# A second adapter landing buffer for row tile 1 placed over later storage, with reordered opening schedules for the gather queue, the split lanes and the tensor engine

A Trainium2 kernel in raw Bass, reviewed for correctness before it was run.

## The reference

~~~python
import numpy as np
import jax
import jax.numpy as jnp
def _softmax(x, axis=-1):
    return jax.nn.softmax(x, axis=axis)
def _gelu(x):
    return jax.nn.gelu(x, approximate=True)
def _silu(x):
    return jax.nn.silu(x)
def _sigmoid(x):
    return jax.nn.sigmoid(x)
def _layernorm(x, axis=-1, eps=1e-05):
    m = jnp.mean(x, axis=axis, keepdims=True)
    v = jnp.var(x, axis=axis, keepdims=True)
    return (x - m) / jnp.sqrt(v + eps)
def _scatter_add(tgt, idx, src, axis=0):
    return tgt.at[idx].add(src)
def _segment_sum(src, seg, n):
    return jax.ops.segment_sum(src, seg, n)
kernel_name = 'mk_cond_resid_d4_seqx_r8_13f0e5'
def setup_inputs(seed: int=0):
    np.random.seed(seed)
    _w = jnp.asarray
    def _rec_inputs():
        import jax
        import jax.numpy as jnp
        _rk = jax.random.key(seed)
        x = 7.22e-05 + 1 * jax.random.normal(jax.random.fold_in(_rk, 1), (64, 32, 512), jnp.float32)
        _lenS = 32 - jax.random.randint(jax.random.fold_in(_rk, 7), (64,), 0, max(1, 32 // 4) + 1, jnp.int32)
        _lenS2 = 32 - jax.random.randint(jax.random.fold_in(_rk, 8), (64,), 0, max(1, 32 // 4) + 1, jnp.int32)
        itok_B_2_6 = jax.random.randint(jax.random.fold_in(_rk, 11), (64,), 2, 7, jnp.int32)
        itok_B_0_15 = jax.random.randint(jax.random.fold_in(_rk, 12), (64,), 0, 16, jnp.int32)
        itok_B_0_7 = jax.random.randint(jax.random.fold_in(_rk, 13), (64,), 0, 8, jnp.int32)
        return (x, itok_B_2_6, itok_B_0_15, itok_B_0_7)
    x, itok_B_2_6, itok_B_0_15, itok_B_0_7 = _rec_inputs()
    def _L0_cond_setup():
        import jax, jax.numpy as jnp
        import numpy as np
        B, N, H, F = (4, 64, 512, 1376)
        L, R, RANK = (1, 16, 16)
        SCALE = 0.5
        key = jax.random.key(seed)
        ks = jax.random.split(key, 12)
        nrm = lambda k, shape, fan: jax.random.normal(k, shape, jnp.float32) * fan ** (-0.5)
        inp = {'x': jax.random.normal(ks[0], (B, N, H), jnp.float32), 'W_gate': nrm(ks[1], (F, H), H), 'W_up': nrm(ks[2], (F, H), H), 'W_down': nrm(ks[3], (H, F), F), 'A_gate': nrm(ks[4], (L, R, RANK, H), H), 'B_gate': nrm(ks[5], (L, R, F, RANK), RANK), 'A_up': nrm(ks[6], (L, R, RANK, H), H), 'B_up': nrm(ks[7], (L, R, F, RANK), RANK), 'A_down': nrm(ks[8], (L, R, RANK, F), F), 'B_down': nrm(ks[9], (L, R, H, RANK), RANK), 'lora_indices': jax.random.randint(ks[10], (B,), 0, R), 'layer_idx': 0}
        return inp
    _L0_cond_all = _L0_cond_setup()
    _L0_cond_in = {k: v for k, v in _L0_cond_all.items() if k in ('W_gate', 'W_up', 'W_down', 'A_gate', 'B_gate', 'A_up', 'B_up', 'A_down', 'B_down')}
    del _L0_cond_all
    def _L1_cond_setup():
        import jax, jax.numpy as jnp
        import numpy as np
        B, C, T = (64, 32, 512)
        S, D = (16, 32)
        key = jax.random.key(seed)
        k1, k2, k3 = jax.random.split(key, 3)
        x = jax.random.normal(k1, (B, C, T), dtype=jnp.float32)
        condition = jax.random.randint(k2, (B,), 0, S, dtype=jnp.int64)
        bound = float(np.sqrt(6.0 / C))
        weights = jax.random.uniform(k3, (S, C, D), dtype=jnp.float32, minval=-bound, maxval=bound)
        return {'x': x, 'condition': condition, 'weights': weights}
    _L1_cond_all = _L1_cond_setup()
    _L1_cond_in = {k: v for k, v in _L1_cond_all.items() if k in ('weights',)}
    del _L1_cond_all
    def _L2_cond_setup():
        import jax, jax.numpy as jnp
        import numpy as np
        TOP_K = 2
        LANG_BIAS = 5.0
        SCALING = 32.0 / 16.0
        LANGUAGE_PAD_ID = -1
        key = jax.random.key(seed)
        ks = jax.random.split(key, 6)
        B, T, D, O, E, R = (4, 256, 512, 512, 8, 16)
        x = jax.random.normal(ks[0], (B, T, D), dtype=jnp.float32)
        language_ids = jax.random.randint(ks[1], (B,), 0, E).astype(jnp.int64)
        W = jax.random.normal(ks[2], (O, D), dtype=jnp.float32) * (1.0 / np.sqrt(D))
        Wr = jax.random.normal(ks[3], (E, D), dtype=jnp.float32) * (1.0 / np.sqrt(D))
        A = jax.random.normal(ks[4], (E, R, D), dtype=jnp.float32) * (1.0 / np.sqrt(D))
        Bm = jax.random.normal(ks[5], (O, R), dtype=jnp.float32) * 0.0
        Bm = jnp.broadcast_to(Bm, (E, O, R)) + jax.random.normal(ks[5], (E, O, R), dtype=jnp.float32) * 0.02
        return {'x': x, 'language_ids': language_ids, 'W': W, 'Wr': Wr, 'A': A, 'B': Bm}
    _L2_cond_all = _L2_cond_setup()
    _L2_cond_in = {k: v for k, v in _L2_cond_all.items() if k in ('W', 'Wr', 'A', 'B')}
    del _L2_cond_all
    def _L3_cond_setup():
        import jax, jax.numpy as jnp
        import numpy as np
        NUM_CONDITIONS = 16
        IN_CH = 32
        OUT_CH = 32
        B = 64
        T = 512
        key = jax.random.key(seed)
        k_x, k_w, k_c = jax.random.split(key, 3)
        x = jax.random.normal(k_x, (B, IN_CH, T), dtype=jnp.float32)
        bound = float(np.sqrt(6.0 / IN_CH))
        weights = jax.random.uniform(k_w, (NUM_CONDITIONS, IN_CH, OUT_CH), dtype=jnp.float32, minval=-bound, maxval=bound)
        condition = jax.random.randint(k_c, (B,), 0, NUM_CONDITIONS, dtype=jnp.int64)
        return {'x': x, 'weights': weights, 'condition': condition}
    _L3_cond_all = _L3_cond_setup()
    _L3_cond_in = {k: v for k, v in _L3_cond_all.items() if k in ('weights',)}
    del _L3_cond_all
    return {'x': x, 'itok_B_2_6': itok_B_2_6, 'itok_B_0_15': itok_B_0_15, 'itok_B_0_7': itok_B_0_7, 'L0_cond_W_gate': _L0_cond_in['W_gate'], 'L0_cond_W_up': _L0_cond_in['W_up'], 'L0_cond_W_down': _L0_cond_in['W_down'], 'L0_cond_A_gate': _L0_cond_in['A_gate'], 'L0_cond_B_gate': _L0_cond_in['B_gate'], 'L0_cond_A_up': _L0_cond_in['A_up'], 'L0_cond_B_up': _L0_cond_in['B_up'], 'L0_cond_A_down': _L0_cond_in['A_down'], 'L0_cond_B_down': _L0_cond_in['B_down'], 'L1_cond_weights': _L1_cond_in['weights'], 'L2_cond_W': _L2_cond_in['W'], 'L2_cond_Wr': _L2_cond_in['Wr'], 'L2_cond_A': _L2_cond_in['A'], 'L2_cond_B': _L2_cond_in['B'], 'L3_cond_weights': _L3_cond_in['weights']}
def reference(x, itok_B_2_6, itok_B_0_15, itok_B_0_7, L0_cond_W_gate, L0_cond_W_up, L0_cond_W_down, L0_cond_A_gate, L0_cond_B_gate, L0_cond_A_up, L0_cond_B_up, L0_cond_A_down, L0_cond_B_down, L1_cond_weights, L2_cond_W, L2_cond_Wr, L2_cond_A, L2_cond_B, L3_cond_weights):
    import jax
    import jax.numpy as jnp
    def _L0_cond_ref(x, W_gate, W_up, W_down, A_gate, B_gate, A_up, B_up, A_down, B_down, lora_indices, layer_idx):
        import jax, jax.numpy as jnp
        import numpy as np
        B, N, H, F = (4, 64, 512, 1376)
        L, R, RANK = (1, 16, 16)
        SCALE = 0.5
        def lora_add(base, inp, A, B):
            Ab = A[layer_idx][lora_indices]
            Bb = B[layer_idx][lora_indices]
            t = jnp.einsum('bri,bni->bnr', Ab, inp)
            return base + jnp.einsum('bor,bnr->bno', Bb, t) * SCALE
        gate = lora_add(jnp.einsum('bnh,fh->bnf', x, W_gate), x, A_gate, B_gate)
        up = lora_add(jnp.einsum('bnh,fh->bnf', x, W_up), x, A_up, B_up)
        act = jax.nn.silu(gate) * up
        down = lora_add(jnp.einsum('bnf,hf->bnh', act, W_down), act, A_down, B_down)
        return down
    def _L1_cond_ref(x, condition, weights):
        import jax, jax.numpy as jnp
        import numpy as np
        B, C, T = (64, 32, 512)
        S, D = (16, 32)
        W = weights[condition]
        return jnp.einsum('bct,bcd->bdt', x, W)
    def _L2_cond_ref(x, language_ids, W, Wr, A, B):
        import jax, jax.numpy as jnp
        import numpy as np
        TOP_K = 2
        LANG_BIAS = 5.0
        SCALING = 32.0 / 16.0
        LANGUAGE_PAD_ID = -1
        base = jnp.einsum('btd,od->bto', x, W)
        E = Wr.shape[0]
        logits = jnp.einsum('btd,ed->bte', x.astype(jnp.float32), Wr.astype(jnp.float32))
        expert_targets = language_ids
        valid = expert_targets >= 0
        tgt = jnp.where(valid, expert_targets, 0)
        bias = jax.nn.one_hot(tgt, E, dtype=logits.dtype) * LANG_BIAS
        bias = jnp.where(valid[:, None], bias, 0.0)
        logits = logits + bias[:, None, :]
        topw, topi = jax.lax.top_k(logits, TOP_K)
        weights = jax.nn.softmax(topw, axis=-1)
        gates = jnp.sum(jax.nn.one_hot(topi, E, dtype=weights.dtype) * weights[..., None], axis=-2)
        gates = gates.astype(x.dtype)
        h = jnp.einsum('btd,erd->bter', x, A)
        lora_out = jnp.einsum('bter,bte,eor->bto', h, gates, B)
        return base + SCALING * lora_out
    def _L3_cond_ref(x, weights, condition):
        import jax, jax.numpy as jnp
        import numpy as np
        NUM_CONDITIONS = 16
        IN_CH = 32
        OUT_CH = 32
        B = 64
        T = 512
        W = weights[condition]
        return jnp.einsum('bct,bcd->bdt', x, W)
    x = x + _L0_cond_ref(x, L0_cond_W_gate, L0_cond_W_up, L0_cond_W_down, L0_cond_A_gate, L0_cond_B_gate, L0_cond_A_up, L0_cond_B_up, L0_cond_A_down, L0_cond_B_down, itok_B_2_6, 0)
    x = x + _L1_cond_ref(x, itok_B_0_15, L1_cond_weights)
    x = x + _L2_cond_ref(x, itok_B_0_7, L2_cond_W, L2_cond_Wr, L2_cond_A, L2_cond_B)
    x = x + _L3_cond_ref(x, L3_cond_weights, itok_B_0_15)
    return x
_drawn_inputs = setup_inputs
def setup_inputs(seed=0):
    import zlib
    import numpy as np
    out = dict(_drawn_inputs(seed))
    spreads = {}
    factors = {}
    for name, (base, spread) in spreads.items():
        noise = np.random.default_rng([zlib.crc32(name.encode()), seed]).standard_normal(out[name].shape)
        drawn = base * np.exp(spread * noise) if base else spread * noise
        out[name] = jnp.asarray(drawn.astype(out[name].dtype))
    for name, factor in factors.items():
        out[name] = (out[name] * factor).astype(out[name].dtype)
    return out
~~~

## The kernel before

This version passed the check below.

Parts that the change does not touch are left out, as marked.

~~~python
from contextlib import ExitStack
import numpy as np
import concourse.bass as bass
from concourse import mybir
F32 = mybir.dt.float32
F32R = mybir.dt.float32r
I32 = mybir.dt.int32
U32 = mybir.dt.uint32
ALU = mybir.AluOpType
ACT = mybir.ActivationFunctionType
AX_X = mybir.AxisListType.X
P = 128
BATCHES, CH, H = 64, 32, 512
F = 1376
RANK = 16
ADAPTERS = 16
CONDS = 16
EXPERTS = 8
LORA_SCALE = 0.5
LANG_BIAS = 5.0
SCALING = 2.0
ROWS = BATCHES * CH
HC = H // P
NT = ROWS // P
TB = P // CH
TR = TB * RANK
FC = -(-F // P)
CHUNKS = [(1024, F), (0, 512), (512, 1024)]
NC = len(CHUNKS)
STEPS = NT * NC
AW = 2 * TR
GATE0 = CHUNKS[0][1] - CHUNKS[0][0]
GATE0_PITCH = AW + GATE0 + AW
HALF = H // 2
AD_HALF = TR // 2
D_COLS = HALF + AD_HALF
A_GU = HC * 2 * RANK
A_WORDS = A_GU + FC * RANK
W13_FIRST = 8
BD = 6
H_HALF = EXPERTS * RANK // 2
# ... lines 42 to 49 left out
WD_ORDER = [f for n in range(NC) for f in pieces_of(n)]
CONST_COLS = {}
def const_array():
    p = np.arange(P)
    blocks = {
        "ident": np.eye(P),
        "scale_ch": LORA_SCALE * (p[:, None] // CH == np.arange(TB)[None, :]),
        "is_rank": p[:, None] // RANK % TB == np.arange(TB)[None, :],
        "is_ch": p[:, None] // CH == np.arange(TB)[None, :],
        "row_rank": (p % RANK)[:, None],
        "row_ch": (p % CH)[:, None],
        "row": p[:, None],
# ... lines 62 to 68 left out
CONSTS = const_array()
ORDER = [(0, 0), (0, 1), (1, 0), (0, 2), (1, 1), (1, 2)] + [(i, n) for i in range(2, NT) for n in range(NC)]
FREE = 6
def step_of(i, n):
    return ORDER.index((i, n))
def slot(s):
    return (0, 1, 2, 0, 1, 0)[s] if s < FREE else (s + 1) % 2
def slot_before(s):
    return max((k for k in range(s) if slot(k) == slot(s)), default=None)
def down_no(s):
    i, n = ORDER[s]
# ... lines 80 to 82 left out
def x_pieces(i):
    return [(0, HC // 2), (HC // 2, HC)] if i == 0 else [(0, HC)]
def wgu_items(n, m):
    return [("wgu", n, m, c) for c in range(HC)]
def wd_items(n):
    return [("wd", f) for f in pieces_of(n)]
def first_items():
    w = wgu_items(0, 0)
    return [("x", 0, 0), w[0], w[1], ("x", 0, 1), w[2], w[3]] + wgu_items(0, 1) + [("x", 1, 0)]
def plain_loads(s):
    if s < 0:
        return (first_items() + wgu_items(1, 0) + wgu_items(1, 1) + wgu_items(2, 0) + wd_items(0) + wgu_items(2, 1)
                + wd_items(1) + wd_items(2))
    if s == 4:
        return [("x", 2, 0)]
    i, n = ORDER[s]
    return [("x", i + 1, 0)] if n == 0 and 2 <= i < NT - 1 else []
def a_items(i):
    return [("a", i, b) for b in range(TB)]
def pool_jobs(s):
    if s < FREE:
        return {-1: a_items(0) + [("b", 0), ("b", 1)],
                0: a_items(1) + [("b", 2)],
                1: [("b", 3)] + wd_items(0) + [("bd", 0)],
                2: wd_items(1) + [("b", 4)] + a_items(2),
                3: [("b", 5)] + wd_items(2),
                4: [("b", 6)],
                5: [("bd", 1)]}[s]
    i, n = ORDER[s]
    out = []
    if s + 1 < STEPS:
        out.append(("b", s + 1))
    if n < 2 and i + 1 < NT:
        out += [("a", i + 1, b) for b in range(n * TB // 2, (n + 1) * TB // 2)]
    if n == 2:
        out.append(("bd", i))
    if 0 <= s - W13_FIRST < NT:
        out.append(("w13", s - W13_FIRST))
    return out
def lane_jobs(s):
    if s <= FREE:
        w2u = wgu_items(2, 1)
        return {-1: first_items() + [("at", 0)],
                0: wgu_items(1, 0) + [("tm", 0), ("b", 0), ("t", 0), ("adt", 0)] + wgu_items(1, 1)
                + [("b", 1), ("gate", 0)],
                1: wgu_items(2, 0) + wd_items(0) + [("gate", 1), ("at", 1), ("act", 0), w2u[0], w2u[1], ("tm", 1),
                                                    w2u[2], w2u[3]],
                2: [("b", 2), ("t", 1), ("b", 3), ("gate", 2), ("adt", 1)],
                3: [("gate", 3)] + wd_items(1) + [("act", 1), ("b", 4)],
                4: [("gate", 4), ("bd", 0), ("act", 2)] + wd_items(2) + [("b", 5), ("x", 2, 0)],
                5: [("tdm", 0), ("td", 0), ("act", 3), ("x1", 0), ("at", 2), ("gate", 5), ("b", 6)],
                6: [("act", 4), ("tm", 2), ("act", 5), ("t", 2), ("adt", 2), ("bd", 1), ("tdm", 1), ("gate", 6),
                    ("b", 7)]}[s]
    i, n = divmod(s, NC)
    jobs = []
    if n == 0:
        if i < NT:
            jobs.append(("tm", i))
        jobs.append(("act", s - 1))
        if i < NT:
            jobs += [("t", i), ("bd", i - 1), ("tdm", i - 1), ("gate", s), ("b", s + 1)]
        else:
            jobs += [("bd", i - 1), ("tdm", i - 1), ("td", i - 1), ("x1", i - 1)]
    elif n == 1:
        jobs += [("td", i - 1), ("act", s - 1), ("x1", i - 1)]
        if i + 1 < NT:
            jobs.append(("x", i + 1, 0))
        jobs += [("gate", s), ("b", s + 1)]
    else:
        jobs.append(("act", s - 1))
        if i + 1 < NT:
            jobs.append(("at", i + 1))
        jobs.append(("gate", s))
        if i + 1 < NT:
            jobs += [("b", s + 1), ("adt", i + 1)]
    return jobs
NO_SPLIT = ("gate", "tm", "tdm", "x1")
def bass_conditioned_residual_chain(nc, x_t, x_rows, it_lora, it_cond, it_lang, wgu, wd, a_all, b_d,
# ... lines 161 to 165 left out
    with ExitStack() as ctx:
        def sb(name, shape, dt=F32, stack=ctx):
            return stack.enter_context(nc.sbuf_tensor(name, [P, *shape], dt))
        def ps(name, shape, stack=ctx):
            return stack.enter_context(nc.psum_tensor(name, [P, *shape], F32))
        def sb_raw(name, shape, stack=ctx):
            with nc.sbuf_tensor(name + "_raw", [P, *shape], F32) as raw:
                pass
            return sb(name, shape, F32R, stack), raw
        def sem(name):
            return ctx.enter_context(nc.semaphore(name))
# ... lines 177 to 179 left out
        warm = sb("warm", [1])
        idx_batch = sb("idx_batch", [BATCHES], U32)
        idx_rank = sb("idx_rank", [NT], U32)
        idx_ch = sb("idx_ch", [NT], U32)
        w13_raw = sb("w13_raw", [NT, 2 * CH])
        x_scratch = nc.dram_tensor("x_after_l0", [ROWS, H], F32, kind="Internal").ap()
        def const(name):
            a, b = CONST_COLS[name]
            return const_sb[:, a:b]
        ident = const("ident")
        mem_a = ExitStack()
        a_raw = sb("a_raw", [TB, A_WORDS], F32, mem_a)
        xt0, xt0_raw = sb_raw("xt0", [2, HC, P], mem_a)
        wg0_sb, wg0_raw = sb_raw("wg0_sb", [2, HC, GATE0_PITCH], mem_a)
        wu0_sb, wu0_raw = sb_raw("wu0_sb", [2, HC, GATE0], mem_a)
        w1_sb, w1_raw = sb_raw("w1_sb", [2, 2, HC, width(1)], mem_a)
        w2_sb, w2_raw = sb_raw("w2_sb", [2, 2, HC, width(2)], mem_a)
        xt1, xt1_raw = sb_raw("xt1", [2, HC, P], mem_a)
        xt, xt_raw = (xt0, xt1), (xt0_raw, xt1_raw)
        wd_sb, wd_raw = sb_raw("wd_sb", [FC, 2, 2, AD_HALF + HALF + AD_HALF], mem_a)
        act = sb("act", [2, H], F32, mem_a)
        act_hl = sb("act_hl", [2, 2, HC, P], F32R, mem_a)
        b_sel, b_raw = sb_raw("b_sel", [2, 2, 2 * H], mem_a)
        t_m = sb("t_m", [2, 2, TR], F32, mem_a)
        t_hl = sb("t_hl", [2, 2, P], F32R, mem_a)
        picked = t_m[:, 0, 0, :]
        td = sb("td", [2, TR], F32, mem_a)
        td_hl = sb("td_hl", [P], F32R, mem_a)
        bd_hl, bd_hl_raw = sb_raw("bd_hl", [2, H], mem_a)
        x_res = sb("x_res", [2, H], F32, mem_a)
        mem_a.close()
        banks_a = ExitStack()
        gu_ps = {i: [ps(f"gu_ps{i}_{m}", [H], banks_a) for m in range(2)] for i in (1, 0)}
        down_ps = ps("down_ps", [2, H], banks_a)
        act_t = ps("act_t", [HC, P], banks_a)
        t_ps = ps("t_ps", [HC, P], banks_a)
        banks_a.close()
        x1 = sb("x1", [2, H])
        route = sb("route", [2, 64])
        w2ra_hl, w2ra_raw = sb_raw("w2ra_hl", [2, HC, L2_COLS])
        x2 = sb("x2", [3, H])
        bd_raw = sb("bd_raw", [2, 2, P])
        lang5 = sb("lang5", [NT, EXPERTS])
# ... lines 223 to 237 left out
        def pieces(t):
            return [(0, H)] if t < NT - 1 else [(0, HALF), (HALF, H)]
        def l3_of(t, n):
            a, b = pieces(t)[n]
            return (l3_ps if t < NT - 1 else (l1_ps, hgt_ps)[n])[:, a:b]
        def halves(v, a, b):
            return v[:, a:b].rearrange("p (j n) -> p j n", n=HALF)
        def base_of(t, a, b):
            return l2_ps[t % 2][:, a // HALF:b // HALF, 0:HALF]
        def logits_of(t):
            at = L2_WIDTH[0]
            return l2_ps[t % 2][:, 1, at:at + EXPERTS]
        def h_of(t):
            return l2_ps[t % 2][:, :, HALF:HALF + H_HALF].rearrange("p j (e r) -> p j e r", r=RANK)
        s_const = sem("s_const")
        s_const2 = sem("s_const2")
        s_warm = sem("s_warm")
        s_idx = sem("s_idx")
        s_wgu_in = [[[sem(f"s_wgu_in{n}_{m}_{c}") for c in range(HC)] for m in range(2)] for n in range(NC)]
        s_wd_in = [sem(f"s_wd_in{f}") for f in range(FC)]
        s_x0_in = [sem(f"s_x0_in{h}") for h in range(2)]
        s_xt_in = [sem(f"s_xt_in{i}") for i in range(2)]
        s_a_in = sem("s_a_in")
        s_b_in = [sem(f"s_b_in{i}") for i in range(2)]
        s_bd_in = sem("s_bd_in")
        s_xin = [sem(f"s_xin{i}") for i in range(2)]
        s_xout = [sem(f"s_xout{i}") for i in range(2)]
        s_tx = sem("s_tx")
        s_tm = sem("s_tm")
        s_tt = sem("s_tt")
        s_gu = sem("s_gu")
        s_silu = sem("s_silu")
        s_mul = sem("s_mul")
        s_actt = sem("s_actt")
        s_hi = sem("s_hi")
        s_wdlo = sem("s_wdlo")
        s_lo = sem("s_lo")
        s_d = sem("s_d")
        s_tdm = sem("s_tdm")
        s_tdt = sem("s_tdt")
        s_dl = sem("s_dl")
        s_x1 = sem("s_x1")
        s_w = [sem(f"s_w{c}") for c in range(HC + 1)]
        s_w13 = sem("s_w13")
        s_x1in = [sem(f"s_x1in{i}") for i in range(2)]
# ... lines 283 to 311 left out
        def wgu_parts(n, m, c):
            if n == 0 and m == 0:
                own = slice(AW, AW + GATE0)
                return wg0_raw[:, 1, c, own], wg0_sb[:, 0, c, own], wg0_sb[:, 1, c, own]
            if n == 0:
                return wu0_raw[:, 1, c, :], wu0_sb[:, 0, c, :], wu0_sb[:, 1, c, :]
            w, raw = ((w1_sb, w1_raw), (w2_sb, w2_raw))[n - 1]
            return raw[:, m, 1, c, :], w[:, m, 0, c, :], w[:, m, 1, c, :]
        def gate_moving(i, n, c):
            if n or i < 2:
# ... lines 322 to 324 left out
        def a_slot(i):
            return slice(0, AW) if i % 2 == 0 else slice(AW + GATE0, GATE0_PITCH)
        def bank(s, m):
            return gu_ps[slot(s)][m][:] if slot(s) < 2 else down_ps[:, m, :]
        def gate_of(s):
            i, n = ORDER[s]
            at = AW if n == 0 and i % 2 == 0 else 0
            return bank(s, 0)[:, at:at + width(n)]
        def up_of(s):
            return bank(s, 1)[:, 0:width(ORDER[s][1])]
        def t_of(i):
            at = 0 if i % 2 == 0 else GATE0
            return bank(step_of(i, 0), 0)[:, at:at + AW]
        def act_of(s):
            w = width(ORDER[s][1])
            return act[:, slot(s), 0:w] if slot(s) < 2 else x_res[:, 1, 0:w]
        def base_cols(i):
            at = (1 - i % 2) * AD_HALF
# ... lines 343 to 346 left out
        def parts(job):
# ... lines 348 to 358 left out
            if kind == "b":
                k, w = job[1] % 2, 2 * width(ORDER[job[1]][1])
                return b_raw[:, k, 1, 0:w], b_sel[:, k, 0, 0:w], b_sel[:, k, 1, 0:w]
            if kind == "bd":
                return bd_hl_raw[:, 1, :], bd_hl[:, 0, :], bd_hl[:, 1, :]
            raise ValueError(kind)
        def landing(it):
            kind = it[0]
            if kind == "wgu":
                return s_wgu_in[it[1]][it[2]][it[3]], 16
            if kind == "wd":
                return s_wd_in[it[1]], 16
            if kind == "x":
                return (s_x0_in[it[2]], 16) if it[1] == 0 else (s_xt_in[it[1] % 2], 16 * ((it[1] + 1) // 2))
            if kind == "b":
                return s_b_in[it[1] % 2], 16 * (it[1] // 2 + 1)
            if kind == "bd":
                return s_bd_in, 16 * (it[1] + 1)
            raise ValueError(kind)
        def a_of(job):
            kind, i = job
            if kind == "at":
                return [(a_raw[:, :, 0:A_GU].rearrange("p b (c w) -> p c b w", c=HC),
                         *[wg0_sb[:, part, :, a_slot(i)].rearrange("p c (b w) -> p c b w", b=TB)
                           for part in range(2)])]
            out = []
            for half in range(2):
                first = half * TB // 2
                cols = slice(0, AD_HALF) if i % 2 == 0 else slice(AD_HALF + HALF, 2 * AD_HALF + HALF)
                out.append((a_raw[:, first:first + TB // 2, A_GU:].rearrange("p b (c r) -> p c b r", r=RANK),
                            *[wd_sb[:, :, part, half, cols].rearrange("p c (b r) -> p c b r", r=RANK)
                              for part in range(2)]))
            return out
        def w2_parts(n):
            if n < HC:
                return w2ra_raw[:, 1, n, :], w2ra_hl[:, 0, n, :], w2ra_hl[:, 1, n, :]
            return b2_raw[:, 1, :], b2_hl[:, 0, :], b2_hl[:, 1, :]
        def s_lo_of(job):
            return lo_no[job]
        def chunk_done(n):
            return STEPS - NC + n + 1
        block = ctx.enter_context(nc.Block())
        @block.sync
        def _(sp):
            def store_tile(i):
                sp.wait_ge(s_x1, i + 1)
                sp.dma_start(x_scratch[i * P:(i + 1) * P, :], x_res[:, i % 2, :]).then_inc(s_xout[i % 2], 16)
            def load(it):
                kind = it[0]
                dst = parts(it)[0]
                if kind == "wgu":
                    _, n, m, c = it
                    at = 2 * HC * CHUNKS_AT[n] + (m * HC + c) * width(n)
                    src = wgu[:, at:at + width(n)]
                elif kind == "wd":
                    src = wd[it[1] * P:it[1] * P + cw(it[1]), :].rearrange("p (j n) -> p j n", n=HALF)
                else:
                    _, i, h = it
                    if i >= 2:
                        sp.wait_ge(s_gu, gu_done(i - 2))
                    a, b = x_pieces(i)[h]
                    src = x_t[:, i, a * P:b * P].rearrange("p (c n) -> p c n", n=P)
                sp.dma_start(dst, src).then_inc(landing(it)[0], 16)
            def load_tile(t):
                sp.wait_ge(s_xout[t % 2], 16 * (t // 2 + 1))
# ... lines 424 to 427 left out
            for s in range(-1, STEPS):
# ... lines 429 to 433 left out
                if s == STEPS - 3:
                    sp.wait_ge(s_lo, s_lo_of(("adt", NT - 1)))
                    load_tile(0)
                    load_tile(1)
# ... lines 438 to 461 left out
                if t < NT:
                    load_tile(t)
                if t >= 5:
                    u = t - 5
                    for n, (a, b) in enumerate(pieces(u)):
                        sp.wait_ge(s_y, u + n + 1)
                        sp.dma_start(out[u * P:(u + 1) * P, a:b], y[:, u % 2, a:b]).then_inc(s_out[u % 2], 16)
            for i in range(2):
                sp.wait_ge(s_out[i], 16 * sum(len(pieces(t)) for t in range(i, NT, 2)))
        @block.gpsimd
        def _(pool):
            def gather(dst, table, idx, s):
                nc.gpsimd.indirect_dma_start(
                    out=dst, out_offset=None, in_=table,
                    in_offset=bass.IndirectOffsetOnAxis(ap=idx, axis=0)).then_inc(s, 16)
            def gather_item(it):
                kind = it[0]
                if kind == "a":
                    _, i, b = it
                    if b == 0 and i == 0:
                        pool.wait_ge(s_idx, IDX_BATCH)
                    elif b == 0:
                        pool.wait_ge(s_lo, s_lo_of(("adt", i - 1)))
                    at = i * TB + b
                    gather(a_raw[:, b, :], a_all, idx_batch[:, at:at + 1], s_a_in)
                elif kind == "b":
                    s = it[1]
                    if s == 0:
                        pool.wait_ge(s_idx, IDX_RANK)
                    if s >= 2:
                        pool.wait_ge(s_gu, s - 1)
                    i, n = ORDER[s]
                    gather(parts(it)[0], b_gu[n], idx_rank[:, i:i + 1], landing(it)[0])
                elif kind == "bd":
                    i = it[1]
                    if i >= 1:
                        pool.wait_ge(s_dl, i)
                    gather(parts(it)[0], b_d, idx_rank[:, i:i + 1], landing(it)[0])
                else:
                    t = it[1]
                    if t == 0:
                        pool.wait_ge(s_idx, N_IDX)
                    gather(w13_raw[:, t, :], w13, idx_ch[:, t:t + 1], s_w13)
            def block_diagonals(t):
                if t >= 2:
                    pool.wait_ge(s_bdlo, t - 1)
                if t == 0:
                    pool.wait_ge(s_gu, chunk_done(0))
                    pool.wait_ge(s_w13, 16 * NT)
                for m in range(2):
                    ins = pool.tensor_tensor(
                        bd_raw[:, t % 2, m, :].rearrange("p (b d) -> p b d", b=TB),
                        w13_raw[:, t, m * CH:(m + 1) * CH].unsqueeze(1).to_broadcast([P, TB, CH]),
                        const("is_ch").unsqueeze(2).to_broadcast([P, TB, CH]), ALU.mult)
                ins.then_inc(s_bd, 1)
            def lows(t):
                pool.wait_ge(s_bdhi, t + 1)
                pool.tensor_tensor(bd13_hl[:, t % BD, 1, :, :], bd_raw[:, t % 2, :, :],
                                   bd13_hl[:, t % BD, 0, :, :].bitcast(F32), ALU.subtract).then_inc(s_bdlo, 1)
                pool.wait_ge(s_x1hi, t + 1)
                pool.tensor_tensor(x1_hl[:, t % 2, 1, :], x1[:, t % 2, :],
                                   x1_hl[:, t % 2, 0, :].bitcast(F32), ALU.subtract).then_inc(s_x1lo, 1)
            def low_x3(t):
                pool.wait_ge(s_x3hi, t + 1)
                pool.tensor_tensor(x3_hl[:, t % 2, 1, :], x3[:, t % 3, :],
                                   x3_hl[:, t % 2, 0, :].bitcast(F32), ALU.subtract).then_inc(s_x3lo, 1)
            for s in range(-1, STEPS):
                for job in pool_jobs(s):
                    if job[0] == "wd":
                        raw, h, l = parts(job)
                        pool.wait_ge(s_hi, hi_no[job])
                        pool.tensor_tensor(l, raw, h.bitcast(F32), ALU.subtract).then_inc(s_wdlo, 1)
                    else:
                        gather_item(job)
                if s == STEPS - 2:
# ... lines 537 to 551 left out
        def _(sc):
# ... lines 553 to 557 left out
            def hi_all(operands):
                for raw, h, _ in operands:
                    ins = sc.copy(h, raw)
                ins.then_inc(s_hi, 1)
            def job_hi(job):
                kind = job[0]
                if kind in ("x1", "tm", "tdm"):
                    return
                if kind == "gate":
                    s = job[1]
                    sc.wait_ge(s_gu, s + 1)
                    if slot_before(s) is not None:
                        sc.wait_ge(s_actt, down_no(slot_before(s)) + 1)
                    sc.activation(act_of(s), gate_of(s), ACT.Silu).then_inc(s_silu, 1)
                elif kind == "act":
                    d = job[1]
                    sc.wait_ge(s_actt, d + 1)
                    if d >= 2:
                        sc.wait_ge(s_d, d - 1)
                    for k, j0, j1 in act_blocks(d):
                        ins = sc.copy(act_hl[0:k, d % 2, 0, j0:j1, :], act_t[0:k, j0:j1, :])
                    ins.then_inc(s_hi, 1)
                elif kind == "at":
                    sc.wait_ge(s_a_in, 16 * TB * (job[1] + 1))
                    hi_all(a_of(job))
                elif kind == "adt":
                    i = job[1]
                    if i >= 2:
                        sc.wait_ge(s_d, (i - 1) * NC)
                    hi_all(a_of(job))
                elif kind == "t":
                    i = job[1]
                    sc.wait_ge(s_tt, i + 1)
                    if i >= 2:
                        sc.wait_ge(s_gu, gu_done(i - 2))
                    hi(t_hl[:, i % 2, :, :], t_ps[:, 0:2, :])
                elif kind == "td":
                    i = job[1]
                    sc.wait_ge(s_tdt, i + 1)
                    if i >= 1:
                        sc.wait_ge(s_dl, i)
                    hi(td_hl[:], t_ps[:, 2, :])
                else:
                    landed, value = landing(job)
                    sc.wait_ge(landed, value)
                    raw, h, _ = parts(job)
                    hi(h, raw)
            def high_x2t(t):
                sc.wait_ge(s_x2t, t + 1)
# ... lines 607 to 634 left out
            def high_w2(n):
                sc.wait_ge(s_w[n], 16)
                raw, h, _ = w2_parts(n)
                sc.copy(h, raw).then_inc(s_whi, 1)
            for s in range(-1, STEPS + 1):
                for job in lane_jobs(s):
                    if job == ("gate", STEPS - 1):
                        highs(1)
                    if job == ("td", NT - 1):
# ... lines 644 to 667 left out
        def _(ve):
# ... lines 669 to 679 left out
            def batch_indices():
                ve.wait_ge(s_const, 32)
                step(ve.tensor_scalar(idx_batch[:], itok[:, 0, :], float(P), const("row"), ALU.mult, ALU.add))
                assert sub[0] == IDX_BATCH
            def rank_indices():
                pick(0, "is_rank", TB)
                step(ve.tensor_scalar(idx_rank[:], sel[:, 0, :], float(RANK), const("row_rank"),
                                      ALU.mult, ALU.add))
                assert sub[0] == IDX_RANK
            def tile_indices():
                ve.wait_ge(s_const2, 32)
                pick(1, "is_ch", TB)
                step(ve.tensor_scalar(idx_ch[:], sel[:, 1, :], float(CH), const("row_ch"), ALU.mult, ALU.add))
                pick(2, "is_ch", TB)
                assert sub[0] == N_IDX
            def lo(out_, raw, high):
                return ve.tensor_tensor(out_, raw, high.bitcast(F32), ALU.subtract)
            def mask_t(i):
# ... lines 698 to 718 left out
            def job_lo(job):
# ... lines 720 to 754 left out
                else:
                    raw, h, l = parts(job)
                    ins = lo(l, raw, h)
                ins.then_inc(s_lo, 1)
            def add_x2(t):
                ve.wait_ge(s_l1, t + 1)
# ... lines 761 to 786 left out
            def route_gates(t):
# ... lines 788 to 798 left out
                ve.tensor_tensor(hg[:, t % 2, :].rearrange("p (j e r) -> p j e r", j=2, r=RANK), h_of(t),
                                 g0.rearrange("p (j e) -> p j e", j=2).unsqueeze(3).to_broadcast(
                                     [P, 2, EXPERTS // 2, RANK]), ALU.mult).then_inc(s_hg, 1)
            def low_hgt(t):
                ve.wait_ge(s_hgthi, t + 1)
# ... lines 804 to 828 left out
            def low_w2(n):
                ve.wait_ge(s_whi, n + 1)
                raw, h, l = w2_parts(n)
                lo(l, raw, h).then_inc(s_wlo, 1)
            for s in range(-1, STEPS + 1):
                for job in lane_jobs(s):
# ... lines 835 to 882 left out
        def _(pe):
# ... lines 884 to 892 left out
            def x_a(i):
                pe.wait_ge(s_lo, s_lo_of(("at", i)))
                for c in range(HC):
                    mm = product(t_of(i), x_of(i, c), [wg0_sb[:, part, c, a_slot(i)] for part in range(2)], False, False)
                mm.then_inc(s_tx, 1)
            def gate(s, c0, c1):
                i, n = ORDER[s]
                out_ = gate_of(s) if n or i < 2 else bank(s, 0)[:, 0:AW + GATE0]
                if c0 == 0 and slot_before(s) is not None:
                    pe.wait_ge(s_mul, slot_before(s) + 1)
                if c0 == 0 and n == 0 and i >= 1:
                    pe.wait_ge(s_lo, s_lo_of(("x", i, 0)))
                if c0 == 0 and n == 0 and i >= 2:
                    pe.wait_ge(s_lo, s_lo_of(("at", i)))
                for c in range(c0, c1):
                    if i == 0:
                        pe.wait_ge(s_lo, s_lo_of(("wgu", n, 0, c)))
                        if n == 0 and c % 2 == 0:
                            pe.wait_ge(s_lo, s_lo_of(("x", 0, c // 2)))
                    mm = product(out_, x_of(i, c), gate_moving(i, n, c), c == 0, False)
                if n == 0 and i >= 2 and c1 == HC:
                    mm.then_inc(s_tx, 1)
            def up(s, c0, c1):
                i, n = ORDER[s]
                for c in range(c0, c1):
                    if i == 0:
                        pe.wait_ge(s_lo, s_lo_of(("wgu", n, 1, c)))
                    product(up_of(s), x_of(i, c), wgu_parts(n, 1, c)[1:], c == 0, False)
            def transpose_t(i):
# ... lines 922 to 925 left out
            def adapters(s):
                i, n = ORDER[s]
                w = width(n)
                pe.wait_ge(s_lo, s_lo_of(("b", s)))
                if n == 0:
                    pe.wait_ge(s_lo, s_lo_of(("t", i)))
                for m in range(2):
                    mm = stacked((gate_of, up_of)[m](s), t_hl[:, i % 2, m, :],
                                 [b_sel[:, s % 2, part, m * w:(m + 1) * w] for part in range(2)])
                mm.then_inc(s_gu, 1)
            def transpose_act(d):
# ... lines 937 to 939 left out
                if d >= 1:
                    pe.wait_ge(s_lo, s_lo_of(("act", d - 1)))
                for j, f in enumerate(pieces_of(n)):
                    w = cw(f)
                    mm = pe.transpose(act_t[0:w, j, :], act_of(s)[:, j * P:j * P + w], ident)
                mm.then_inc(s_actt, 1)
            def down(d):
                i, n = divmod(d, NC)
                pe.wait_ge(s_lo, s_lo_of(("act", d)))
                if d == 0:
                    pe.wait_ge(s_mul, step_of(1, 0) + 1)
                if n == 0:
                    pe.wait_ge(s_lo, s_lo_of(("adt", i)))
                    if i >= 1:
                        pe.wait_ge(s_x1, i)
                at = i % 2 * AD_HALF
                for j, f in enumerate(pieces_of(n)):
# ... lines 957 to 960 left out
                    for half in range(2):
                        mm = product(down_ps[:, half, 0:D_COLS], a_hl,
                                     [wd_sb[0:w, f, part, half, at:at + D_COLS] for part in range(2)],
                                     n == 0 and j == 0, False)
                mm.then_inc(s_d, 1)
            def transpose_td(i):
                pe.wait_ge(s_tdm, i + 1)
                pe.transpose(t_ps[:, 2, :], td[:].rearrange("p d n -> p (d n)"), ident).then_inc(s_tdt, 1)
            def down_adapters(i):
                pe.wait_ge(s_lo, max(s_lo_of(("td", i)), s_lo_of(("bd", i))))
                for half in range(2):
                    cols = slice(half * HALF, (half + 1) * HALF)
# ... lines 973 to 977 left out
            def l1(t):
                pe.wait_ge(s_x1lo, t + 1)
                if t == 0:
                    pe.wait_ge(s_mul, STEPS - 1)
                else:
                    pe.wait_ge(s_x2, t)
                mix(l1_ps[:], t, 0, x1_hl).then_inc(s_l1, 1)
# ... lines 985 to 991 left out
            def l2_base(t, half, c0=0, c1=HC):
# ... lines 993 to 1001 left out
                for c in range(c0, c1):
                    if t == 0 and half == 1:
                        pe.wait_ge(s_wlo, c + 1)
                    x_hl = x2t_hl[:, t % 2, 0, c, :], x2t_hl[:, t % 2, 1, c, :]
# ... lines 1006 to 1025 left out
            def l3(t):
                if t == NT - 1:
                    pe.wait_ge(s_x2, NT)
                    pe.wait_ge(s_hgtlo, NT)
                elif t >= 1:
                    pe.wait_ge(s_y, t)
                for n, (a, b) in enumerate(pieces(t)):
                    pe.wait_ge(s_x3lo, t + n + 1)
                    mix(l3_of(t, n), t, 1, x3_hl[:, :, :, a:b]).then_inc(s_l3, 1)
            def whole(part, s):
                part(s, 0, HC)
            whole(gate, 0)
            whole(up, 0)
            whole(gate, 2)
            whole(up, 2)
            x_a(0)
            gate(1, 0, HC // 2)
            transpose_t(0)
            gate(1, HC // 2, HC)
            adapters(0)
            whole(up, 1)
            adapters(1)
            whole(gate, 3)
            x_a(1)
            transpose_act(0)
            up(3, 0, HC // 2)
            transpose_t(1)
            up(3, HC // 2, HC)
            adapters(2)
            adapters(3)
            down(0)
            whole(gate, 4)
            transpose_act(1)
            whole(up, 4)
            adapters(4)
            down(1)
            transpose_act(2)
            gate(5, 0, HC // 2)
            down(2)
            gate(5, HC // 2, HC)
            transpose_td(0)
            transpose_act(3)
            up(5, 0, HC // 2)
            down_adapters(0)
            up(5, HC // 2, HC)
            adapters(5)
            down(3)
            transpose_act(4)
            whole(gate, 6)
            down(4)
            transpose_act(5)
            whole(up, 6)
            transpose_t(2)
            down(5)
            adapters(6)
            for s in range(FREE + 1, STEPS):
                i, n = ORDER[s]
                gate(s, 0, HC // 2)
                if n == 1:
                    transpose_td(i - 1)
                gate(s, HC // 2, HC)
                transpose_act(s - 1)
                up(s, 0, HC // 2)
                if n == 1:
                    down_adapters(i - 1)
                if s == STEPS - 1:
                    l1(0)
                up(s, HC // 2, HC)
                if n == 0:
                    transpose_t(i)
                else:
                    adapters(s)
                if s == STEPS - 1:
# ... lines 1099 to 1129 left out
IDX_BATCH = 1
IDX_RANK = IDX_BATCH + 3
N_IDX = IDX_RANK + 3 + 2
CHUNKS_AT = [sum(width(k) for k in range(n)) for n in range(NC)]
# ... lines 1134 to 1137 left out
def kernel(**inputs):
    import concourse.bacc as bacc
    from concourse.bass_utils import run_bass_kernel_spmd
    a = {k: np.asarray(v) for k, v in inputs.items()}
    def chunk_t(w, n):
        return w.T[:, CHUNKS[n][0]:CHUNKS[n][1]].reshape(HC, P, -1).transpose(1, 0, 2).reshape(P, -1)
    rows = a["x"].reshape(ROWS, H)
    ab = ADAPTERS * RANK
    b_gate, b_up = (a[f"L0_cond_B_{k}"][0].transpose(0, 2, 1).reshape(ab, F) for k in ("gate", "up"))
    a_down = np.zeros((ADAPTERS, RANK, FC * P), np.float32)
    a_down[:, :, :F] = a["L0_cond_A_down"][0]
    a_gu = np.stack([a[f"L0_cond_A_{k}"][0].reshape(ADAPTERS, RANK, HC, P) for k in ("gate", "up")], axis=1)
    a_all = np.concatenate([a_gu.transpose(0, 4, 3, 1, 2).reshape(ADAPTERS * P, -1),
                            a_down.reshape(ADAPTERS, RANK, FC, P).transpose(0, 3, 2, 1).reshape(ADAPTERS * P, -1)],
                           axis=1)
    a_l2 = a["L2_cond_A"].reshape(EXPERTS * RANK, H)
    arrays = {
        "x_t": rows.T.reshape(HC, P, NT, P).transpose(1, 2, 0, 3).reshape(P, NT, HC * P),
        "x_rows": rows,
        "it_lora": a["itok_B_2_6"], "it_cond": a["itok_B_0_15"], "it_lang": a["itok_B_0_7"],
        "wgu": np.concatenate([chunk_t(a[f"L0_cond_W_{k}"], n) for n in range(NC) for k in ("gate", "up")], axis=1),
        "wd": a["L0_cond_W_down"].T,
        "a_all": a_all,
        "b_d": a["L0_cond_B_down"][0].transpose(0, 2, 1).reshape(ab, H),
        "w13": np.concatenate([a["L1_cond_weights"], a["L3_cond_weights"]], axis=2).reshape(CONDS * CH, 2 * CH),
        "w2ra_t": np.concatenate([a["L2_cond_W"][:HALF], a_l2[:H_HALF], a["L2_cond_W"][HALF:], a_l2[H_HALF:],
                                  a["L2_cond_Wr"]]).T,
        "b2": a["L2_cond_B"].transpose(0, 2, 1).reshape(EXPERTS * RANK, H),
        "consts": CONSTS,
    }
# ... lines 1168 to 1171 left out
    args = [nc.dram_tensor(k, v.shape, mybir.dt.from_np(v.dtype), kind="ExternalInput").ap()
            for k, v in arrays.items()]
    args.append(nc.dram_tensor("out", (ROWS, H), F32, kind="ExternalOutput").ap())
# ... lines 1175 to 1178 left out
~~~

## The change

The opening of the first layer is shortened by gathering the LoRA A rows of row tile 1 early, into their own buffer `a_raw1`, so they need not wait for tile 0's rows to be consumed. The buffer costs no extra SBUF because it takes the space of `act_hl`, which is filled only once the first activations are transposed. A separate semaphore `s_a1_in` counts its gathers. The lane jobs, pool jobs and tensor-engine order for the first steps are rearranged so that `at 1`, `tm 1`, `t 1` and `adt 1` run earlier.

~~~diff
--- before.py
+++ after.py
@@ -100,13 +100,13 @@
 def a_items(i):
     return [("a", i, b) for b in range(TB)]
 def pool_jobs(s):
     if s < FREE:
-        return {-1: a_items(0) + [("b", 0), ("b", 1)],
-                0: a_items(1) + [("b", 2)],
-                1: [("b", 3)] + wd_items(0) + [("bd", 0)],
-                2: wd_items(1) + [("b", 4)] + a_items(2),
-                3: [("b", 5)] + wd_items(2),
+        return {-1: a_items(0) + [("b", 0)] + a_items(1) + [("b", 1)],
+                0: [("b", 2)],
+                1: [("b", 3)] + wd_items(0),
+                2: [("bd", 0)] + wd_items(1) + [("b", 4)],
+                3: [("b", 5)] + wd_items(2) + a_items(2),
                 4: [("b", 6)],
                 5: [("bd", 1)]}[s]
     i, n = ORDER[s]
     out = []
@@ -120,17 +120,15 @@
         out.append(("w13", s - W13_FIRST))
     return out
 def lane_jobs(s):
     if s <= FREE:
-        w2u = wgu_items(2, 1)
         return {-1: first_items() + [("at", 0)],
                 0: wgu_items(1, 0) + [("tm", 0), ("b", 0), ("t", 0), ("adt", 0)] + wgu_items(1, 1)
-                + [("b", 1), ("gate", 0)],
-                1: wgu_items(2, 0) + wd_items(0) + [("gate", 1), ("at", 1), ("act", 0), w2u[0], w2u[1], ("tm", 1),
-                                                    w2u[2], w2u[3]],
-                2: [("b", 2), ("t", 1), ("b", 3), ("gate", 2), ("adt", 1)],
-                3: [("gate", 3)] + wd_items(1) + [("act", 1), ("b", 4)],
-                4: [("gate", 4), ("bd", 0), ("act", 2)] + wd_items(2) + [("b", 5), ("x", 2, 0)],
+                + [("b", 1), ("gate", 0), ("at", 1)],
+                1: wgu_items(2, 0) + [("tm", 1), ("gate", 1), ("t", 1)] + wd_items(0) + [("adt", 1)],
+                2: wgu_items(2, 1) + [("b", 2), ("act", 0), ("b", 3), ("gate", 2)],
+                3: wd_items(1) + [("gate", 3), ("act", 1), ("b", 4)],
+                4: wd_items(2) + [("gate", 4), ("bd", 0), ("act", 2), ("b", 5), ("x", 2, 0)],
                 5: [("tdm", 0), ("td", 0), ("act", 3), ("x1", 0), ("at", 2), ("gate", 5), ("b", 6)],
                 6: [("act", 4), ("tm", 2), ("act", 5), ("t", 2), ("adt", 2), ("bd", 1), ("tdm", 1), ("gate", 6),
                     ("b", 7)]}[s]
     i, n = divmod(s, NC)
@@ -197,8 +195,10 @@
         xt1, xt1_raw = sb_raw("xt1", [2, HC, P], mem_a)
         xt, xt_raw = (xt0, xt1), (xt0_raw, xt1_raw)
         wd_sb, wd_raw = sb_raw("wd_sb", [FC, 2, 2, AD_HALF + HALF + AD_HALF], mem_a)
         act = sb("act", [2, H], F32, mem_a)
+        with nc.sbuf_tensor("a_raw1", [P, TB, A_WORDS], F32) as a_raw1:
+            pass
         act_hl = sb("act_hl", [2, 2, HC, P], F32R, mem_a)
         b_sel, b_raw = sb_raw("b_sel", [2, 2, 2 * H], mem_a)
         t_m = sb("t_m", [2, 2, TR], F32, mem_a)
         t_hl = sb("t_hl", [2, 2, P], F32R, mem_a)
@@ -257,8 +257,9 @@
         s_wd_in = [sem(f"s_wd_in{f}") for f in range(FC)]
         s_x0_in = [sem(f"s_x0_in{h}") for h in range(2)]
         s_xt_in = [sem(f"s_xt_in{i}") for i in range(2)]
         s_a_in = sem("s_a_in")
+        s_a1_in = sem("s_a1_in")
         s_b_in = [sem(f"s_b_in{i}") for i in range(2)]
         s_bd_in = sem("s_bd_in")
         s_xin = [sem(f"s_xin{i}") for i in range(2)]
         s_xout = [sem(f"s_xout{i}") for i in range(2)]
@@ -376,17 +377,18 @@
                 return s_bd_in, 16 * (it[1] + 1)
             raise ValueError(kind)
         def a_of(job):
             kind, i = job
+            raw = a_raw1 if i == 1 else a_raw
             if kind == "at":
-                return [(a_raw[:, :, 0:A_GU].rearrange("p b (c w) -> p c b w", c=HC),
+                return [(raw[:, :, 0:A_GU].rearrange("p b (c w) -> p c b w", c=HC),
                          *[wg0_sb[:, part, :, a_slot(i)].rearrange("p c (b w) -> p c b w", b=TB)
                            for part in range(2)])]
             out = []
             for half in range(2):
                 first = half * TB // 2
                 cols = slice(0, AD_HALF) if i % 2 == 0 else slice(AD_HALF + HALF, 2 * AD_HALF + HALF)
-                out.append((a_raw[:, first:first + TB // 2, A_GU:].rearrange("p b (c r) -> p c b r", r=RANK),
+                out.append((raw[:, first:first + TB // 2, A_GU:].rearrange("p b (c r) -> p c b r", r=RANK),
                             *[wd_sb[:, :, part, half, cols].rearrange("p c (b r) -> p c b r", r=RANK)
                               for part in range(2)]))
             return out
         def w2_parts(n):
@@ -479,12 +481,13 @@
                 if kind == "a":
                     _, i, b = it
                     if b == 0 and i == 0:
                         pool.wait_ge(s_idx, IDX_BATCH)
-                    elif b == 0:
-                        pool.wait_ge(s_lo, s_lo_of(("adt", i - 1)))
+                    elif b == 0 and i >= 2:
+                        pool.wait_ge(s_lo, s_lo_of(("adt", 0 if i == 2 else i - 1)))
                     at = i * TB + b
-                    gather(a_raw[:, b, :], a_all, idx_batch[:, at:at + 1], s_a_in)
+                    dst, landed = (a_raw1, s_a1_in) if i == 1 else (a_raw, s_a_in)
+                    gather(dst[:, b, :], a_all, idx_batch[:, at:at + 1], landed)
                 elif kind == "b":
                     s = it[1]
                     if s == 0:
                         pool.wait_ge(s_idx, IDX_RANK)
@@ -577,9 +580,12 @@
                     for k, j0, j1 in act_blocks(d):
                         ins = sc.copy(act_hl[0:k, d % 2, 0, j0:j1, :], act_t[0:k, j0:j1, :])
                     ins.then_inc(s_hi, 1)
                 elif kind == "at":
-                    sc.wait_ge(s_a_in, 16 * TB * (job[1] + 1))
+                    if job[1] == 1:
+                        sc.wait_ge(s_a1_in, 16 * TB)
+                    else:
+                        sc.wait_ge(s_a_in, 16 * TB * max(job[1], 1))
                     hi_all(a_of(job))
                 elif kind == "adt":
                     i = job[1]
                     if i >= 2:
@@ -1044,14 +1050,14 @@
             gate(1, HC // 2, HC)
             adapters(0)
             whole(up, 1)
             adapters(1)
-            whole(gate, 3)
             x_a(1)
+            gate(3, 0, HC // 2)
+            transpose_t(1)
+            gate(3, HC // 2, HC)
             transpose_act(0)
-            up(3, 0, HC // 2)
-            transpose_t(1)
-            up(3, HC // 2, HC)
+            whole(up, 3)
             adapters(2)
             adapters(3)
             down(0)
             whole(gate, 4)
~~~

## The check

The check is the build for the chip, then a run in the instruction-level simulator with its race detector on. The run must end, and the outputs must be finite and agree with the reference within bounds. The ways it can end:

A. it passes
B. a data race: two accesses to the same memory (SBUF, PSUM or DRAM) that nothing orders, a PSUM bank conflict among them
C. a semaphore race: a wait that different increments can meet, or an increment or clear that is not ordered with a wait and can change what the wait sees
D. deadlock or hang: instructions wait on each other for ever, whether the build finds the cycle, the simulator stops, or the run times out
E. NaN or inf turns up in an output or on the way
F. wrong values: finite, but they differ from the reference by more than the check allows
G. a read of memory that was never written or still holds another tile's data, or an access out of bounds
H. the build refuses the kernel: no space, an operand or instruction that the hardware rules do not allow, or a check of the builder such as low-precision accumulation
I. the chip stops the program with an error

## The review, before the run

**Size and place of the new buffer.** `A_WORDS` is 128 + 11·16 = 304, so `a_raw1` holds 4·304 = 1216 words per partition. It is allocated and released just before `act_hl`, which has 2·2·4·128 = 2048 words, so it lies wholly inside `act_hl`. Slot 0 high parts are words 0–511, slot 0 low parts 512–1023, and slot 1 starts at 1024. There is no space problem.

**Filling it.** Four gathers add 64 to `s_a1_in`, and `sc.wait_ge(s_a1_in, 16 * TB)` waits for all of them. Nothing earlier uses those bytes. Safe.

**Counts on `s_a_in`.** The waits are 64 for tile 0, 128 for tile 2 and 192 for tile 3, which is `16 * TB * max(job[1], 1)`. Tile 1 no longer contributes. The gather for tile 2 waits for the low of `("adt", 0)`, the last reader of `a_raw`. Safe.

**Reuse of the bytes by `act_hl`.** `a_raw1` has two readers per job: ScalarE copies the high part, then VectorE computes `raw - high`.
- The `at 1` low is ordered before later work, because `x_a(1)` waits for it.
- The `adt 1` low reads, in its first half, words 128–303 and 432–607.
- `("act", 0)` on ScalarE writes `act_hl[0:k, 0, 0, j0:j1, :]`. Chunk 0 is 352 wide, three pieces, so that is words 0–383. Words 128–303 collide.

Lane order puts `("adt", 1)` before `("act", 0)`, but that orders each engine only with itself. The Trainium skill's architecture page says each engine has its own instruction stream and meets the others only through semaphores.

ScalarE's waits between the two jobs are:
- the landings of `wgu_items(2, 1)`, from the sync queue;
- the landing of `("b", 2)`, whose gather waits only for `s_gu >= 1`;
- `sc.wait_ge(s_actt, d + 1)`, with no `s_d` wait because d = 0.

The `s_actt` path goes through the tensor engine. Before `transpose_act(0)` it has waited for `("at", 1)`, for `("wgu", 2, 0, 3)`, for `tm 1` through `transpose_t(1)`, and for the step 0 product. All of these come before `adt 1` in the vector lane. The first tensor-engine wait that covers the `adt 1` low is `up(3)` on `("wgu", 2, 1, 0)`, and the new order places it after `transpose_act(0)`. So nothing orders the VectorE read of `a_raw1` before the ScalarE write of `act_hl`. Four wide copies and `b 2` usually separate them in time, so the values may well be right, but that is not an ordering.

The hidden lines of `transpose_act` could hold another wait. Their number fits the index arithmetic and the `s_mul` wait alone.

**Later overlaps.** `("act", 1)` reaches words from 1024. It follows `gate 2`, which needs `s_gu >= 3`, hence `adapters(2)` and `up(3)`, hence the `adt 1` low. The `act 0` low runs on VectorE itself. Safe.

**PSUM.** `x_a(1)` still follows `gate(2)` in the same bank. `gate(3)` writes slot 0 after `s_mul >= 1`. `transpose_t(1)` follows `adapters(0)`, which waited for the `t 0` low. Safe.

**Deadlock.** `t 1` needs `transpose_t(1)`, which needs the first half of `gate(3)` and `tm 1`; both come earlier in the lanes. Pool's `wd_items(1)` waits for lane 3 highs, which need only `b 2`, `b 3` and `act 0` before them. `a_items(2)` after `wd_items(2)` is still ahead of `at 2` in lane 5. No cycle found.

**Numerics and layout.** `a_of` uses the same rearrangement on either source, so there is no change.

The least trusted place is `("act", 0)` writing over `a_raw1`.

Chances: A 13%, B 78%, C 2%, D 3%, E 1%, F 1%, G 1%, H 1%, I 0%.

Forecast: B

## The result

The version failed with a data race.

~~~text
RaceCondition: Single-core race (core 0)
WRITE(act_hl) without proper synchronization with prior op READ(a_raw1) which is Activation instruction #39, but this WRITE is only synchronized with Activation instructions through #33.
Prior Instruction I-1025 : ACT TensorCopy out=[dt.float32r@wd_sb_set+288:[[14080, 128], [1280, 11], [1, 32]]] in=[dt.float32@a_raw1_set+128:[[1216, 128], [16, 11], [304, 2], [1, 16]]] 
Current Instruction I-1038 : ACT TensorCopy wait:S[s_actt]>=1 out=[dt.float32r@act_hl_set:[[2048, 128], [1, 256]]] in=[dt.float32@act_t_set:[[512, 128], [1, 256]]] 
  Fil
~~~

## The repair

A later version passed the same check. Against the failing version:

~~~diff
--- before.py
+++ after.py
@@ -569,18 +569,20 @@
                 if kind == "gate":
                     s = job[1]
                     sc.wait_ge(s_gu, s + 1)
                     if slot_before(s) is not None:
                         sc.wait_ge(s_actt, down_no(slot_before(s)) + 1)
                     sc.activation(act_of(s), gate_of(s), ACT.Silu).then_inc(s_silu, 1)
                 elif kind == "act":
                     d = job[1]
                     sc.wait_ge(s_actt, d + 1)
+                    if d == 0:
+                        sc.wait_ge(s_lo, s_lo_of(("adt", 1)))
                     if d >= 2:
                         sc.wait_ge(s_d, d - 1)
                     for k, j0, j1 in act_blocks(d):
                         ins = sc.copy(act_hl[0:k, d % 2, 0, j0:j1, :], act_t[0:k, j0:j1, :])
                     ins.then_inc(s_hi, 1)
                 elif kind == "at":
                     if job[1] == 1:
                         sc.wait_ge(s_a1_in, 16 * TB)
                     else:
~~~

## Why

**The fault.** The new lines

`with nc.sbuf_tensor("a_raw1", [P, TB, A_WORDS], F32) as a_raw1:`
`    pass`
`act_hl = sb("act_hl", [2, 2, HC, P], F32R, mem_a)`

place the landing buffer on the bytes that `act_hl` takes next. The buffer is 1216 words and `act_hl` is 2048, both from the same start. The reuse is sound only if every reader of `a_raw1` has finished with a word before `act_hl` first writes that word, and `("act", 0)` makes the first of those writes. No line of the change says so. In the version before, job `adt 1` read `a_raw`, which does not share these bytes.

**The message.** The prior read starts at word 128 of `a_raw1` and goes to word 288 of `wd_sb`. That is `A_GU`, and `AD_HALF + HALF` for an odd tile. It is ScalarE's first high copy of `("adt", 1)`, over batches 0 and 1, words 128–303 and 432–607. The current write is 256 words from the start of `act_hl`, the first copy of `("act", 0)`. Words 128–255 are common. Both instructions are on ScalarE.

Its only printed wait is `S[s_actt]>=1`, and that increment comes from `transpose_act(0)`. The latest ScalarE work behind that increment is the high of `("wgu", 2, 0, 3)`, which the second half of `gate(3)` waits for through `s_lo`. After it the lane has `gate 1`, `t 1`, three pieces of `wd_items(0)` and then the first copy of `adt 1`. With one instruction per job that is six places, which matches #33 against #39. The copies in between wait only for DMA landings: `wgu_items(2, 1)` and `("b", 2)`, whose gather waits for `s_gu` at 1.

So the checker does not accept ScalarE's own program order as ordering an earlier read before a later write of the same bytes. It wants a semaphore path, and there is none.

**A second unordered pair by the code.** VectorE's low of `adt 1` reads the same words and is not ordered before the write either. The first tensor-engine wait that implies it is in `up(3)`, placed after `transpose_act(0)`. The printed message stops at the ScalarE pair, so no run shows this one reported.

**The repair.** Two lines remove the fault:

`if d == 0:`
`    sc.wait_ge(s_lo, s_lo_of(("adt", 1)))`

The low of `adt 1` is `raw - high`, so it cannot be right unless the high copies are finished. Its count on `s_lo` therefore stands behind ScalarE's reads and VectorE's. This is a cure: the wait covers all reads of the shared bytes before the first write to them. The later `act_hl` writes of `act 0` and `act 1` come after it too.

It cannot close a cycle, since `adt 1` precedes `act 0` in both lanes and needs nothing from it. The repaired version passed. The other lines of the diff are context; `if d >= 2:` guards another hazard, the reuse of an `act_hl` slot that an earlier `down` reads.

**Not settled.** The wait of VectorE on `s_hi` in `job_lo` is in lines left out. So is ScalarE's opening code, so #33 and #39 are fixed by their difference and the addresses, not by an absolute count. Whether any word would have been wrong in the simulator is not run.

## On a chip

Harm is possible on a chip by the code: nothing holds ScalarE's write back until VectorE's low of `adt 1` has read `a_raw1`, and if VectorE lags, high plus low becomes an activation instead of a down-adapter weight for tile 1, and no line shown would notice it. For the pair that the checker named, both on ScalarE, nothing shown measures whether a later write can overtake an earlier read. No chip run is shown.

## The review in hindsight

The review chose the right letter and the right write. What decided it was computing that `act 0` covers words 0–383 and that `adt 1` reads words 128–303, then walking back from `s_actt` to find that `up(3)` comes after `transpose_act(0)`.

It named a different reader from the tool. It wrote "Lane order puts `("adt", 1)` before `("act", 0)`, but that orders each engine only with itself", and so took ScalarE's own read as ordered. The tool reported exactly that read, because ScalarE's program order does not count for it between these two copies. The review's own walk back already reached the last ScalarE job behind `s_actt`, `("wgu", 2, 0, 3)`. Asking of that job whether it comes after the `adt 1` copies would have shown the pair that the tool reported.

The same assumption stands in "The act 0 low runs on VectorE itself. Safe." That low writes words 512–895, which overlap words that `adt 1` reads, and program order was the only reason given. No run reports that pair.

The deadlock paragraph also left `gate 2` out of the jobs ahead of lane 3; the conclusion does not change.

## What to carry to other kernels

When one buffer is laid over another, list every reader of the old one, both the copy and the subtraction of a split, and find the wait that puts each before the first write of the new one. Do this for readers on the writing engine as well: this check refused a read followed by a write on ScalarE with no semaphore path between them. When instructions are reordered at the same time, walk back from the writer's wait to the last job it really covers, because the wait that would cover the readers may stand behind the signal, as `up(3)` stands behind `transpose_act(0)` here.
